# First full version of a chunked delta-rule mixer and MoE feed-forward block, hand-synchronised over five engines with a three-stage chunk pipeline

A Trainium2 kernel in raw Bass, reviewed for correctness before it was run.

## The reference

~~~python
import numpy as np
import jax
import jax.numpy as jnp
def _softmax(x, axis=-1):
    return jax.nn.softmax(x, axis=axis)
def _gelu(x):
    return jax.nn.gelu(x, approximate=True)
def _silu(x):
    return jax.nn.silu(x)
def _sigmoid(x):
    return jax.nn.sigmoid(x)
def _layernorm(x, axis=-1, eps=1e-05):
    m = jnp.mean(x, axis=axis, keepdims=True)
    v = jnp.var(x, axis=axis, keepdims=True)
    return (x - m) / jnp.sqrt(v + eps)
def _scatter_add(tgt, idx, src, axis=0):
    return tgt.at[idx].add(src)
def _segment_sum(src, seg, n):
    return jax.ops.segment_sum(src, seg, n)
kernel_name = 'mk_metaformer_d1_conv_nchw768_r4_69ce9d'
def setup_inputs(seed: int=0):
    np.random.seed(seed)
    _w = jnp.asarray
    def _rec_inputs():
        import jax
        import jax.numpy as jnp
        _gk = jax.random.key(seed)
        x = -0.0002221 + 1 * jax.random.normal(jax.random.fold_in(_gk, 1), (8, 192, 16, 16), jnp.float32)
        return x
    x = _rec_inputs()
    def _L0_conv_setup():
        import jax, jax.numpy as jnp
        import numpy as np
        CHUNK = 16
        def l2norm(x, eps=1e-06):
            return x * jax.lax.rsqrt(jnp.sum(x * x, axis=-1, keepdims=True) + eps)
        def delta_rule_chunked(q, k, v, beta):
            B, H, L, D = q.shape
            n = L // CHUNK
            def to_chunks(t):
                return jnp.moveaxis(t.reshape(B, H, n, CHUNK, *(t.shape[4:] if t.ndim > 4 else ())) if False else t.reshape(B, H, n, CHUNK, -1) if t.ndim == 4 else t.reshape(B, H, n, CHUNK), 2, 0)
            qc = jnp.moveaxis(q.reshape(B, H, n, CHUNK, D), 2, 0)
            kc = jnp.moveaxis(k.reshape(B, H, n, CHUNK, D), 2, 0)
            vc = jnp.moveaxis(v.reshape(B, H, n, CHUNK, D), 2, 0)
            bc = jnp.moveaxis(beta.reshape(B, H, n, CHUNK), 2, 0)
            strict = jnp.tril(jnp.ones((CHUNK, CHUNK), bool), -1)
            incl = jnp.tril(jnp.ones((CHUNK, CHUNK), bool))
            eye = jnp.eye(CHUNK, dtype=q.dtype)
            def step(S, inp):
                qi, ki, vi, bi = inp
                kk = jnp.einsum('bhid,bhjd->bhij', ki, ki)
                T = eye + jnp.where(strict, bi[..., :, None] * kk, 0.0)
                rhs = bi[..., None] * (vi - jnp.einsum('bhcd,bhde->bhce', ki, S))
                U = jax.scipy.linalg.solve_triangular(T, rhs, lower=True)
                qk = jnp.einsum('bhid,bhjd->bhij', qi, ki)
                O = jnp.einsum('bhcd,bhde->bhce', qi, S) + jnp.einsum('bhij,bhje->bhie', jnp.where(incl, qk, 0.0), U)
                S_new = S + jnp.einsum('bhcd,bhce->bhde', ki, U)
                return (S_new, O)
            S0 = jnp.zeros((B, H, D, D), q.dtype)
            _, O = jax.lax.scan(step, S0, (qc, kc, vc, bc))
            return jnp.moveaxis(O, 0, 2).reshape(B, H, L, D)
        key = jax.random.key(seed)
        ks = jax.random.split(key, 7)
        B, C, Hh, Ww = (8, 192, 16, 16)
        n_heads = 12
        s = 1.0 / np.sqrt(C)
        x = jax.random.normal(ks[0], (B, C, Hh, Ww), jnp.float32)
        Wq = jax.random.normal(ks[1], (C, C), jnp.float32) * s
        Wk = jax.random.normal(ks[2], (C, C), jnp.float32) * s
        Wv = jax.random.normal(ks[3], (C, C), jnp.float32) * s
        Wb = jax.random.normal(ks[4], (C, n_heads), jnp.float32) * s
        Wo = jax.random.normal(ks[5], (C, C), jnp.float32) * s
        return {'x': x, 'Wq': Wq, 'Wk': Wk, 'Wv': Wv, 'Wb': Wb, 'Wo': Wo}
    _L0_conv_all = _L0_conv_setup()
    _L0_conv_in = {k: v for k, v in _L0_conv_all.items() if k in ('Wq', 'Wk', 'Wv', 'Wb', 'Wo')}
    del _L0_conv_all
    def _L0_ffn_setup():
        import jax, jax.numpy as jnp
        import numpy as np
        B, S, D = (4, 256, 192)
        E = 8
        H = 192
        HS = 768
        TOPK_ROUTED = 2
        key = jax.random.key(seed)
        ks = jax.random.split(key, 10)
        w = lambda k, shape: jax.random.normal(k, shape, dtype=jnp.float32) * 0.02
        return {'x': jax.random.normal(ks[0], (B, S, D), dtype=jnp.float32), 'router_w': w(ks[1], (D, E)), 'w_gate': w(ks[2], (E, D, H)), 'w_up': w(ks[3], (E, D, H)), 'w_down': w(ks[4], (E, H, D)), 'ws_gate': w(ks[5], (D, HS)), 'ws_up': w(ks[6], (D, HS)), 'ws_down': w(ks[7], (HS, D)), 'sg_w': w(ks[8], (D, 1)), 'sg_b': jnp.zeros((1,), jnp.float32)}
    _L0_ffn_all = _L0_ffn_setup()
    _L0_ffn_in = {k: v for k, v in _L0_ffn_all.items() if k in ('router_w', 'w_gate', 'w_up', 'w_down', 'ws_gate', 'ws_up', 'ws_down', 'sg_w', 'sg_b')}
    del _L0_ffn_all
    return {'x': x, 'L0_conv_Wq': _L0_conv_in['Wq'], 'L0_conv_Wk': _L0_conv_in['Wk'], 'L0_conv_Wv': _L0_conv_in['Wv'], 'L0_conv_Wb': _L0_conv_in['Wb'], 'L0_conv_Wo': _L0_conv_in['Wo'], 'L0_ffn_router_w': _L0_ffn_in['router_w'], 'L0_ffn_w_gate': _L0_ffn_in['w_gate'], 'L0_ffn_w_up': _L0_ffn_in['w_up'], 'L0_ffn_w_down': _L0_ffn_in['w_down'], 'L0_ffn_ws_gate': _L0_ffn_in['ws_gate'], 'L0_ffn_ws_up': _L0_ffn_in['ws_up'], 'L0_ffn_ws_down': _L0_ffn_in['ws_down'], 'L0_ffn_sg_w': _L0_ffn_in['sg_w'], 'L0_ffn_sg_b': _L0_ffn_in['sg_b']}
def reference(x, L0_conv_Wq, L0_conv_Wk, L0_conv_Wv, L0_conv_Wb, L0_conv_Wo, L0_ffn_router_w, L0_ffn_w_gate, L0_ffn_w_up, L0_ffn_w_down, L0_ffn_ws_gate, L0_ffn_ws_up, L0_ffn_ws_down, L0_ffn_sg_w, L0_ffn_sg_b):
    import jax
    import jax.numpy as jnp
    def _L0_conv_ref(x, Wq, Wk, Wv, Wb, Wo):
        import jax, jax.numpy as jnp
        import numpy as np
        CHUNK = 16
        def l2norm(x, eps=1e-06):
            return x * jax.lax.rsqrt(jnp.sum(x * x, axis=-1, keepdims=True) + eps)
        def delta_rule_chunked(q, k, v, beta):
            B, H, L, D = q.shape
            n = L // CHUNK
            def to_chunks(t):
                return jnp.moveaxis(t.reshape(B, H, n, CHUNK, *(t.shape[4:] if t.ndim > 4 else ())) if False else t.reshape(B, H, n, CHUNK, -1) if t.ndim == 4 else t.reshape(B, H, n, CHUNK), 2, 0)
            qc = jnp.moveaxis(q.reshape(B, H, n, CHUNK, D), 2, 0)
            kc = jnp.moveaxis(k.reshape(B, H, n, CHUNK, D), 2, 0)
            vc = jnp.moveaxis(v.reshape(B, H, n, CHUNK, D), 2, 0)
            bc = jnp.moveaxis(beta.reshape(B, H, n, CHUNK), 2, 0)
            strict = jnp.tril(jnp.ones((CHUNK, CHUNK), bool), -1)
            incl = jnp.tril(jnp.ones((CHUNK, CHUNK), bool))
            eye = jnp.eye(CHUNK, dtype=q.dtype)
            def step(S, inp):
                qi, ki, vi, bi = inp
                kk = jnp.einsum('bhid,bhjd->bhij', ki, ki)
                T = eye + jnp.where(strict, bi[..., :, None] * kk, 0.0)
                rhs = bi[..., None] * (vi - jnp.einsum('bhcd,bhde->bhce', ki, S))
                U = jax.scipy.linalg.solve_triangular(T, rhs, lower=True)
                qk = jnp.einsum('bhid,bhjd->bhij', qi, ki)
                O = jnp.einsum('bhcd,bhde->bhce', qi, S) + jnp.einsum('bhij,bhje->bhie', jnp.where(incl, qk, 0.0), U)
                S_new = S + jnp.einsum('bhcd,bhce->bhde', ki, U)
                return (S_new, O)
            S0 = jnp.zeros((B, H, D, D), q.dtype)
            _, O = jax.lax.scan(step, S0, (qc, kc, vc, bc))
            return jnp.moveaxis(O, 0, 2).reshape(B, H, L, D)
        B, C, Hh, Ww = x.shape
        L = Hh * Ww
        n_heads = Wb.shape[1]
        D = C // n_heads
        t = x.reshape(B, C, L).transpose(0, 2, 1)
        def heads(z):
            return z.reshape(B, L, n_heads, D).transpose(0, 2, 1, 3)
        q = l2norm(heads(jax.nn.silu(t @ Wq)))
        k = l2norm(heads(jax.nn.silu(t @ Wk)))
        v = heads(jax.nn.silu(t @ Wv))
        beta = jax.nn.sigmoid(t @ Wb).transpose(0, 2, 1)
        o = delta_rule_chunked(q, k, v, beta)
        o = o.transpose(0, 2, 1, 3).reshape(B, L, C)
        y = o @ Wo
        out = t + y
        return out.transpose(0, 2, 1).reshape(B, C, Hh, Ww)
    def _L0_ffn_ref(x, router_w, w_gate, w_up, w_down, ws_gate, ws_up, ws_down, sg_w, sg_b):
        import jax, jax.numpy as jnp
        import numpy as np
        B, S, D = (4, 256, 192)
        E = 8
        H = 192
        HS = 768
        TOPK_ROUTED = 2
        probs = jax.nn.softmax(x @ router_w, axis=-1)
        gates, idx = jax.lax.top_k(probs, TOPK_ROUTED)
        gates = gates / jnp.sum(gates, axis=-1, keepdims=True)
        n_exp = router_w.shape[1]
        dense_g = jnp.sum(jax.nn.one_hot(idx, n_exp, dtype=x.dtype) * gates[..., None], axis=-2)
        g = jax.nn.silu(jnp.einsum('bsd,edh->bseh', x, w_gate))
        u = jnp.einsum('bsd,edh->bseh', x, w_up)
        expert_out = jnp.einsum('bseh,ehd->bsed', g * u, w_down)
        routed = jnp.einsum('bse,bsed->bsd', dense_g, expert_out)
        shared = jax.nn.silu(x @ ws_gate) * (x @ ws_up) @ ws_down
        alpha = jax.nn.sigmoid(x @ sg_w + sg_b)
        return alpha * shared + (1.0 - alpha) * routed
    def _gn(v, G=32, eps=1e-05):
        B_, C_, H_, W_ = v.shape
        g = v.reshape(B_, G, C_ // G, H_, W_)
        m = jnp.mean(g, axis=(2, 3, 4), keepdims=True)
        s = jnp.var(g, axis=(2, 3, 4), keepdims=True)
        return ((g - m) / jnp.sqrt(s + eps)).reshape(v.shape)
    def _ln_c(v, eps=1e-06):
        m = jnp.mean(v, axis=1, keepdims=True)
        s = jnp.var(v, axis=1, keepdims=True)
        return (v - m) / jnp.sqrt(s + eps)
    def _ln_t(v, eps=1e-05):
        m = jnp.mean(v, axis=-1, keepdims=True)
        s = jnp.var(v, axis=-1, keepdims=True)
        return (v - m) / jnp.sqrt(s + eps)
    def _to_tokens(v):
        B_, C_, H_, W_ = v.shape
        return v.reshape(B_, C_, H_ * W_).transpose(0, 2, 1)
    def _from_tokens(t, like):
        B_, C_, H_, W_ = like.shape
        return t.transpose(0, 2, 1).reshape(B_, C_, H_, W_)
    x = x + _L0_conv_ref(_ln_c(x), L0_conv_Wq, L0_conv_Wk, L0_conv_Wv, L0_conv_Wb, L0_conv_Wo)
    t = _to_tokens(x)
    t = t + _L0_ffn_ref(_ln_t(t), L0_ffn_router_w, L0_ffn_w_gate, L0_ffn_w_up, L0_ffn_w_down, L0_ffn_ws_gate, L0_ffn_ws_up, L0_ffn_ws_down, L0_ffn_sg_w, L0_ffn_sg_b)
    x = _from_tokens(t, x)
    return x
_drawn_inputs = setup_inputs
def setup_inputs(seed=0):
    import zlib
    import numpy as np
    out = dict(_drawn_inputs(seed))
    spreads = {}
    factors = {'L0_ffn_router_w': 8.0,
     'L0_ffn_w_gate': 8.0,
     'L0_ffn_w_up': 8.0,
     'L0_ffn_w_down': 8.0,
     'L0_ffn_ws_gate': 8.0,
     'L0_ffn_ws_up': 8.0,
     'L0_ffn_ws_down': 8.0,
     'L0_ffn_sg_w': 8.0}
    for name, (base, spread) in spreads.items():
        noise = np.random.default_rng([zlib.crc32(name.encode()), seed]).standard_normal(out[name].shape)
        drawn = base * np.exp(spread * noise) if base else spread * noise
        out[name] = jnp.asarray(drawn.astype(out[name].dtype))
    for name, factor in factors.items():
        out[name] = (out[name] * factor).astype(out[name].dtype)
    return out
~~~

## The kernel

A first version; none has passed the check yet.

The kernel runs the whole block in fp32 with explicit semaphores. It walks 16 token chunks of 128 rows (8 batches × 16 tokens) and overlaps the projections of chunk c+2, the state recurrence of chunk c, the output and router of chunk c-1, the experts of chunk c-2 and the store of chunk c-3. Keys and values are scaled by sqrt(beta), so the triangular solve becomes a plain token-by-token recurrence on VectorE. Normalised k and q go through a DRAM scratch and return broadcast over the value dimension into double-buffered `KB` and `QB`. The middle ten chunks run in a five-trip loop of two.

~~~python
import concourse.bass as bass
from concourse import mybir
from contextlib import ExitStack
F32 = mybir.dt.float32
ALU = mybir.AluOpType
ACT = mybir.ActivationFunctionType
X = mybir.AxisListType.X
NB, C, L = 8, 192, 256
NH, D = 12, 16
T = 16
NC = L // T
P = 128
C0, C1 = P, C - P
BP, BR, HP, HX = 4, 2, 6, 2
G = HP * D
E, H, HS = 8, 192, 768
UN = E + HS // H
HID = UN * H
KT = HID // P
GRP = [(0, 4), (4, 8), (8, 12), (12, 16), (16, 18)]
NG = len(GRP)
RING = 4
NQK, NVB = 2 * C, C + NH
def build(nc, x, Wq, Wk, Wv, Wb, Wo, router_w, w_gate, w_up, w_down, ws_gate, ws_up, ws_down, sg_w, sg_b, out):
    ctx = ExitStack()
    with ctx:
        def sb(name, shape):
            return ctx.enter_context(nc.sbuf_tensor(name, shape, F32))
        def sem(name):
            return ctx.enter_context(nc.semaphore(name))
        kq_dram = nc.dram_tensor("kq_scratch", [NC, 2, BP, HX, BR * T, G], F32, kind="Internal").ap()
        xT0 = sb("xT0", [C0, NB, L])
        low = sb("low", [P, UN * 2 * H])
        xT1 = low[C1:P, 0:NB * L].rearrange("c (b l) -> c b l", b=NB)
        ident = sb("ident", [P, P])
        Wp0, Wp1 = sb("Wp0", [C0, NQK + NVB]), sb("Wp1", [C1, NQK + NVB])
        Wo0, Wo1 = sb("Wo0", [C0, C]), sb("Wo1", [C1, C])
        Wr0, Wr1 = sb("Wr0", [C0, E + 1]), sb("Wr1", [C1, E + 1])
        Wu0 = sb("Wu0", [C0, UN, 2 * H])
        Wu1 = low[0:C1, :].rearrange("c (n h) -> c n h", n=UN)
        Wd = sb("Wd", [P, KT, C])
        xh = sb("xh", [P, NC, C])
        neg_half, eps6, eps5, one = sb("neg_half", [P, 1]), sb("eps6", [P, 1]), sb("eps5", [P, 1]), sb("one", [P, 1])
        sgb, neg_sgb = sb("sgb", [P, 1]), sb("neg_sgb", [P, 1])
        lower = sb("lower", [P, E, E])
        xs0, xs = sb("xs0", [C0, NB, T]), sb("xs1", [P, NB, T])
        xs1 = xs[C1:P]
        st1, mv1 = sb("st1", [P, 6]), sb("mv1", [P, 2])
        ve1, rstd1, nmr1 = sb("ve1", [P, 1]), sb("rstd1", [P, 1]), sb("nmr1", [P, 1])
        h = sb("h", [P, C])
        hT0, hT1 = sb("hT0", [C0, P]), sb("hT1", [C1, P])
        zc = sb("zc", [P, NH])
        qk = sb("qk", [P, 2, HX, HP, D])
        sq = sb("sq", [P, 2, HX, HP, D])
        v = sb("v", [P, HP, HX, D])
        ss, ez, lns, inv = sb("ss", [P, 24]), sb("ez", [P, NH]), sb("lns", [P, 36]), sb("inv", [P, 36])
        ksc = sb("ksc", [P, HX, HP])
        kqn = sb("kqn", [P, 2, HX, G])
        vn = sb("vn", [P, HP, HX, D])
        vT = sb("vT", [P, 2, HP, BR, T])
        KB = sb("KB", [P, 2, BR, T, HP, D])
        QB = sb("QB", [P, 2, BR, T, HP, D])
        Pr = sb("Pr", [P, BR, T, HP, D + 1])
        u = sb("u", [P, 2, BR, HP])
        TT = sb("TT", [P, 2, BR, HP, D])
        SH = sb("SH", [P, 2, T, BR, HP, D])
        PQ = sb("PQ", [P, T // 2 * BR * HP, D])
        oT = sb("oT", [P, HP, BR, T])
        otok = sb("otok", [P, C])
        oc0, oc1 = sb("oc0", [C0, P]), sb("oc1", [C1, P])
        st2, mv2 = sb("st2", [P, 6]), sb("mv2", [P, 2])
        ve2, rstd2, nmr2 = sb("ve2", [P, 1]), sb("rstd2", [P, 1]), sb("nmr2", [P, 1])
        h2 = sb("h2", [P, C])
        h2T0, h2T1 = sb("h2T0", [C0, 2, P]), sb("h2T1", [C1, 2, P])
        negmax, prob = sb("negmax", [P, 1]), sb("prob", [P, E + 1])
        gt, eq, rank = sb("gt", [P, E, E]), sb("eq", [P, E, E]), sb("rank", [P, E])
        sel, den, rden, coef = sb("sel", [P, E]), sb("den", [P, 2]), sb("rden", [P, 2]), sb("coef", [P, 1])
        gate = sb("gate", [P, 2, UN])
        sg, ug = sb("sg", [P, RING, H]), sb("ug", [P, RING, H])
        hid = sb("hid", [P, HID])
        hidT = sb("hidT", [P, 2, 4, P])
        res = sb("res", [P, C])
        bank = [ctx.enter_context(nc.psum_tensor(f"bank{i}", [P, 512], F32)) for i in range(8)]
        bA, bQK, bFa, bDn = bank[0], bank[1], bank[2], bank[3]
        bUp, bHt = bank[4:6], bank[6:8]
        s_x, s_wp, s_wo, s_wr, s_wu, s_wd = (sem(n) for n in ("x_in", "wp_in", "wo_in", "wr_in", "wu_in", "wd_in"))
        s_const, s_zero, s_id, s_low = sem("consts_ready"), sem("state_zero"), sem("ident_ready"), sem("lower_ready")
        s_sgb = sem("sgb_ready")
        s_chain = sem("dve_chain")
        s_pool = sem("pool_chain")
        s_act = sem("act_chain")
        s_xs, s_xT, s_st1, s_rs1, s_nm1, s_h, s_xh = (sem(n) for n in (
            "xs_ready", "xT_ready", "stats1_ready", "rstd1_ready", "nmr1_ready", "h_ready", "xh_ready"))
        s_hTp, s_hT, s_qk, s_vb, s_z, s_qks, s_vs, s_sq, s_ss, s_inv = (sem(n) for n in (
            "hT_psum_ready", "hT_ready", "qk_ready", "vb_ready", "z_ready", "qk_silu_ready", "v_silu_ready",
            "squares_ready", "norms_ready", "inv_ready"))
        s_kn, s_qn, s_vn, s_vT, s_place = (sem(n) for n in (
            "k_normed", "q_normed", "v_normed", "vT_ready", "v_placed"))
        s_scr, s_KB, s_QB = sem("scratch_written"), sem("KB_in"), sem("QB_in")
        s_state, s_pq, s_oT = sem("states_ready"), sem("states_read"), sem("o_summed")
        s_otok, s_ocp, s_oc, s_y, s_st2, s_rs2, s_nm2, s_h2 = (sem(n) for n in (
            "o_by_token", "oc_psum_ready", "oc_ready", "y_ready", "stats2_ready", "rstd2_ready", "nmr2_ready", "h2_ready"))
        s_h2Tp, s_h2T, s_lg, s_nmx, s_pr, s_gate = (sem(n) for n in (
            "h2T_psum_ready", "h2T_ready", "logits_ready", "negmax_ready", "probs_ready", "gates_ready"))
        s_up, s_ug, s_hid = sem("up_ready"), sem("unit_copied"), sem("hidden_ready")
        s_ht, s_htc, s_dg = sem("hidT_psum_ready"), sem("hidT_ready"), sem("down_group_done")
        s_res, s_outp, s_outc, s_out = sem("res_ready"), sem("outT_psum_ready"), sem("out_copied"), sem("out_written")
        block = ctx.enter_context(nc.Block())
        def chunks(eng, prologue, step):
            prologue()
            def it(c, par):
                step(c, par, dict(A=c + 2, A2=c + 1, R=c, Fa=c - 1, Fb=c - 2, Fc=c - 3))
            def edge(c):
                on = dict(A=c + 2, A2=c + 1, R=c, Fa=c - 1, Fb=c - 2, Fc=c - 3)
                step(c, c % 2, {k: n for k, n in on.items() if 0 <= n < NC})
            for c in range(4):
                edge(c)
            with eng.Fori(0, 5) as k:
                for j in range(2):
                    it(eng.snap(k * 2 + (4 + j)), j)
            for c in range(14, NC + 3):
                edge(c)
        def turn_bank(g):
            return g % 2
        def old(w, n):
            return not isinstance(n, int) or n >= 0
        @block.sync
        def _(sp):
            def scratch(a):
                sp.wait_ge(s_kn, a + 1)
                sp.wait_ge(s_qn, a + 1)
                for t in range(2):
                    for bp in range(BP):
                        sp.dma_start(kq_dram[bass.ds(a, 1), t, bp].rearrange("z x r g -> r (z x) g"),
                                     kqn[32 * bp:32 * bp + 32, t]).then_inc(s_scr, 16)
            def spread(a, par):
                sp.wait_ge(s_scr, (a + 1) * 128)
                if old(0, a if not isinstance(a, int) else a - 2):
                    sp.wait_ge(s_state, a * 2 - 2)
                sp.dma_start(KB[:, par].rearrange("p b i h d -> p (b i h d)"),
                             kq_dram[bass.ds(a, 1), 0].rearrange("z b x r g -> (z b x) (r g)").unsqueeze(1).to_broadcast(
                                 [BP * HX, D, BR * T * G])).then_inc(s_KB, 16)
                if old(0, a if not isinstance(a, int) else a - 2):
                    sp.wait_ge(s_pq, a * 2 - 2)
                sp.dma_start(QB[:, par].rearrange("p b i h d -> p (b i h d)"),
                             kq_dram[bass.ds(a, 1), 1].rearrange("z b x r g -> (z b x) (r g)").unsqueeze(1).to_broadcast(
                                 [BP * HX, D, BR * T * G])).then_inc(s_QB, 16)
            def prologue():
                sp.dma_start(xT0[:, :, :], x[:, 0:C0].rearrange("b c l -> c b l")).then_inc(s_x, 16)
                sp.dma_start(xT1[:, :, :], x[:, C0:C].rearrange("b c l -> c b l")).then_inc(s_x, 16)
                for i, w in enumerate((Wq, Wk, Wv)):
                    sp.dma_start(Wp0[:, i * C:i * C + C], w[0:C0, :]).then_inc(s_wp, 16)
                    sp.dma_start(Wp1[:, i * C:i * C + C], w[C0:C, :]).then_inc(s_wp, 16)
                sp.dma_start(Wp0[:, 3 * C:3 * C + NH], Wb[0:C0, :]).then_inc(s_wp, 16)
                sp.dma_start(Wp1[:, 3 * C:3 * C + NH], Wb[C0:C, :]).then_inc(s_wp, 16)
                scratch(0)
                spread(0, 0)
                sp.dma_start(Wo0[:, :], Wo[0:C0, :]).then_inc(s_wo, 16)
                sp.dma_start(Wo1[:, :], Wo[C0:C, :]).then_inc(s_wo, 16)
                sp.dma_start(Wr0[:, 0:E], router_w[0:C0, :]).then_inc(s_wr, 16)
                sp.dma_start(Wr1[:, 0:E], router_w[C0:C, :]).then_inc(s_wr, 16)
                sp.dma_start(Wr0[:, E:E + 1], sg_w[0:C0, :]).then_inc(s_wr, 16)
                sp.dma_start(Wr1[:, E:E + 1], sg_w[C0:C, :]).then_inc(s_wr, 16)
                sp.dma_start(sgb[:, :], sg_b.rearrange("(a n) -> a n", a=1).to_broadcast([P, 1])).then_inc(s_wr, 16)
                for half, we, ws in ((0, w_gate, ws_gate), (H, w_up, ws_up)):
                    for W, lo, hi in ((Wu0, 0, C0), (Wu1, C0, C)):
                        sp.dma_start(W[:, 0:E, half:half + H], we[:, lo:hi, :].rearrange("e c h -> c e h")).then_inc(s_wu, 16)
                        sp.dma_start(W[:, E:UN, half:half + H], ws[lo:hi, :].rearrange("c (s h) -> c s h", h=H)).then_inc(s_wu, 16)
                ke = E * H // P
                sp.dma_start(Wd[:, 0:ke, :], w_down.rearrange("e h c -> (e h) c").rearrange("(k p) c -> p k c", p=P)).then_inc(s_wd, 16)
                sp.dma_start(Wd[:, ke:KT, :], ws_down.rearrange("(k p) c -> p k c", p=P)).then_inc(s_wd, 16)
                scratch(1)
            def step(c, par, on):
                if "A2" in on:
                    spread(on["A2"], 1 - par)
                if "A" in on:
                    scratch(on["A"])
            chunks(sp, prologue, step)
            sp.wait_ge(s_outc, NC)
            sp.dma_start(out[:, 0:C0].rearrange("b c l -> c b l"), xT0[:, :, :]).then_inc(s_out, 16)
            sp.dma_start(out[:, C0:C].rearrange("b c l -> c b l"), xT1[:, :, :]).then_inc(s_out, 16)
            sp.wait_ge(s_out, 32)
        @block.tensor
        def _(pe):
            mm, tr = nc.tensor.matmul, nc.tensor.transpose
            def project(dst, a0, a1, w0, w1):
                mm(dst, a0, w0, start=True, stop=False)
                return mm(dst, a1, w1, start=False, stop=True)
            def turn(b, src):
                tr(b[:, 0:P], src[:, 0:C0], ident[:, :])
                return tr(b[0:C1, P:2 * P], src[:, C0:C], ident[:, :])
            def A_x(a):
                pe.wait_ge(s_xs, a + 1)
                if old(0, a if not isinstance(a, int) else a - 1):
                    pe.wait_ge(s_z, a)
                    pe.wait_ge(s_vs, a)
                tr(bA[:, 0:C0], xs0[:, :, :].rearrange("c b t -> c (b t)"), ident[:, :])
                tr(bA[:, C0:C], xs1.rearrange("c b t -> c (b t)"), ident[C1:P, C1:P]).then_inc(s_xT, 1)
            def A_h(a):
                pe.wait_ge(s_h, a + 1)
                pe.wait_ge(s_xh, a + 1)
                turn(bA, h).then_inc(s_hTp, 1)
            def A_proj(a, first=False):
                if first:
                    pe.wait_ge(s_wp, 8 * 16)
                pe.wait_ge(s_hT, a + 1)
                if old(0, a if not isinstance(a, int) else a - 1):
                    pe.wait_ge(s_qks, a)
                project(bQK[:, 0:NQK], hT0[:, :], hT1[:, :], Wp0[:, 0:NQK], Wp1[:, 0:NQK]).then_inc(s_qk, 1)
                project(bA[:, 0:NVB], hT0[:, :], hT1[:, :], Wp0[:, NQK:], Wp1[:, NQK:]).then_inc(s_vb, 1)
            def Fa_o(f):
                pe.wait_ge(s_otok, f + 1)
                if old(0, f if not isinstance(f, int) else f - 1):
                    pe.wait_ge(s_nmx, f)
                    pe.wait_ge(s_pr, f)
                turn(bFa, otok).then_inc(s_ocp, 1)
            def Fa_y(f, first):
                if first:
                    pe.wait_ge(s_wo, 32)
                pe.wait_ge(s_oc, f + 1)
                project(bFa[:, 0:C], oc0[:, :], oc1[:, :], Wo0[:, :], Wo1[:, :]).then_inc(s_y, 1)
            def Fa_h(f):
                pe.wait_ge(s_h2, f + 1)
                turn(bFa, h2).then_inc(s_h2Tp, 1)
            def Fa_logits(f, fp, first):
                if first:
                    pe.wait_ge(s_wr, 80)
                pe.wait_ge(s_h2T, f + 1)
                project(bFa[:, 0:E + 1], h2T0[:, fp], h2T1[:, fp], Wr0[:, :], Wr1[:, :]).then_inc(s_lg, 1)
            def Fb_up(f, fp, n, first):
                if first and n == 0:
                    pe.wait_ge(s_wu, 8 * 16)
                if n >= 2 or not isinstance(f, int) or f >= 1:
                    pe.wait_ge(s_ug, f * UN + (n - 1))
                project(bUp[n % 2][:, 0:2 * H], h2T0[:, fp], h2T1[:, fp], Wu0[:, n], Wu1[:, n]).then_inc(s_up, 1)
            def Fb_turn(f, g):
                lo, hi = GRP[g]
                pe.wait_ge(s_hid, f * UN + -(-hi * P // H))
                if g >= 2:
                    pe.wait_ge(s_htc, f * NG + (g - 1))
                elif g == 0 and (not isinstance(f, int) or f >= 1):
                    pe.wait_ge(s_htc, f * NG)
                for k in range(lo, hi):
                    last = tr(bHt[turn_bank(g)][:, (k - lo) * P:(k - lo + 1) * P], hid[:, k * P:(k + 1) * P], ident[:, :])
                last.then_inc(s_ht, 1)
            def Fb_down(f, fp, g, first):
                lo, hi = GRP[g]
                if first and g == 0:
                    pe.wait_ge(s_wd, 32)
                pe.wait_ge(s_htc, f * NG + (g + 1))
                if g == 0 and (not isinstance(f, int) or f >= 1):
                    pe.wait_ge(s_outc, f)
                for k in range(lo, hi):
                    last = mm(bDn[:, 0:C], hidT[:, turn_bank(g), k - lo, :], Wd[:, k, :], start=(k == 0), stop=(k == KT - 1))
                last.then_inc(s_dg, 1)
            def Fc_out(f):
                pe.wait_ge(s_res, f + 1)
                turn(bDn, res).then_inc(s_outp, 1)
            def step(c, par, on):
                A, Fa, Fb = on.get("A"), on.get("Fa"), on.get("Fb")
                first = isinstance(c, int)
                if "Fc" in on:
                    Fc_out(on["Fc"])
                if A is not None:
                    A_x(A)
                def up(*ns):
                    if Fb is not None:
                        for n in ns:
                            Fb_up(Fb, par, n, first and Fb == 0)
                def ht(g):
                    if Fb is not None:
                        Fb_turn(Fb, g)
                def dn(g):
                    if Fb is not None:
                        Fb_down(Fb, par, g, first and Fb == 0)
                up(0, 1, 2)
                if A is not None:
                    A_h(A)
                up(3)
                if A is not None:
                    A_proj(A)
                up(4)
                ht(0)
                up(5)
                dn(0)
                if Fa is not None:
                    Fa_o(Fa)
                up(6)
                ht(1)
                if Fa is not None:
                    Fa_y(Fa, first and Fa == 0)
                up(7)
                dn(1)
                if Fa is not None:
                    Fa_h(Fa)
                ht(2)
                up(8)
                dn(2)
                if Fa is not None:
                    Fa_logits(Fa, 1 - par, first and Fa == 0)
                up(9, 10)
                ht(3)
                up(11)
                dn(3)
                ht(4)
                dn(4)
            def prologue():
                pe.wait_ge(s_id, 2)
                for a in range(2):
                    A_x(a)
                    A_h(a)
                    A_proj(a, a == 0)
            chunks(pe, prologue, step)
        @block.scalar
        def _(act):
            f = nc.scalar.activation
            n = [0]
            def chained(ins):
                n[0] += 1
                ins.then_inc(s_act, 1)
                act.wait_ge(s_act, n[0])
            def A_xs(a):
                if old(0, a if not isinstance(a, int) else a - 1):
                    act.wait_ge(s_xT, a)
                at = a * T
                f(xs0[:, :, :], xT0[:, :, bass.ds(at, T)], ACT.Copy)
                f(xs1, xT1[:, :, bass.ds(at, T)], ACT.Copy).then_inc(s_xs, 1)
            def A_h(a):
                act.wait_ge(s_nm1, a + 1)
                f(h[:, :], bA[:, 0:C], ACT.Identity, scale=rstd1[:, 0:1], bias=nmr1[:, 0:1]).then_inc(s_h, 1)
            def A_hT(a):
                act.wait_ge(s_hTp, a + 1)
                f(hT0[:, :], bA[:, 0:P], ACT.Copy)
                f(hT1[:, :], bA[0:C1, P:2 * P], ACT.Copy).then_inc(s_hT, 1)
            def A_silu(a):
                act.wait_ge(s_qk, a + 1)
                if old(0, a if not isinstance(a, int) else a - 1):
                    act.wait_ge(s_kn, a)
                    act.wait_ge(s_qn, a)
                    act.wait_ge(s_ss, a)
                f(qk[:, 0], bQK[:, 0:C].rearrange("p (h x d) -> p x h d", h=HP, x=HX), ACT.Silu)
                f(qk[:, 1], bQK[:, C:2 * C].rearrange("p (h x d) -> p x h d", h=HP, x=HX), ACT.Silu).then_inc(s_qks, 1)
                act.wait_ge(s_vb, a + 1)
                act.wait_ge(s_z, a + 1)
                if old(0, a if not isinstance(a, int) else a - 1):
                    act.wait_ge(s_vn, a)
                f(v[:, :, :, :].rearrange("p h x d -> p (h x d)"), bA[:, 0:C], ACT.Silu).then_inc(s_vs, 1)
                act.wait_ge(s_qks, a + 1)
                f(sq[:, :, :, :, :].rearrange("p t x h d -> p (t x h d)"), qk[:, :, :, :, :].rearrange("p t x h d -> p (t x h d)"),
                  ACT.Square).then_inc(s_sq, 1)
            def A_inv(a):
                act.wait_ge(s_z, a + 1)
                chained(f(ez[:, :], zc[:, :], ACT.Exp, scale=-1.0))
                act.wait_ge(s_ss, a + 1)
                if old(0, a if not isinstance(a, int) else a - 1):
                    act.wait_ge(s_inv, a)
                f(lns[:, 24:36], ez[:, :], ACT.Ln, bias=one[:, 0:1])
                chained(f(lns[:, 0:24], ss[:, :], ACT.Ln, bias=eps6[:, 0:1]))
                if old(0, a if not isinstance(a, int) else a - 1):
                    act.wait_ge(s_kn, a)
                    act.wait_ge(s_qn, a)
                    act.wait_ge(s_vn, a)
                f(inv[:, :], lns[:, :], ACT.Exp, scale=-0.5).then_inc(s_inv, 1)
            def place(a, par, half):
                if half == 0:
                    act.wait_ge(s_vT, a + 1)
                if old(0, a if not isinstance(a, int) else a - 1):
                    act.wait_ge(s_state, a * 2 - 1 + half)
                lo = half * (T // 2)
                f(Pr[:, :, lo:lo + T // 2, :, D], vT[:, par, :, :, lo:lo + T // 2].rearrange("p h b i -> p b i h"),
                  ACT.Copy, scale=-1.0).then_inc(s_place, 1)
            def Fa_oc(q):
                act.wait_ge(s_ocp, q + 1)
                f(oc0[:, :], bFa[:, 0:P], ACT.Copy)
                f(oc1[:, :], bFa[0:C1, P:2 * P], ACT.Copy).then_inc(s_oc, 1)
            def Fa_h(q):
                act.wait_ge(s_nm2, q + 1)
                if old(0, q if not isinstance(q, int) else q - 1):
                    act.wait_ge(s_h2Tp, q)
                f(h2[:, :], xh[:, bass.ds(q, 1), :].rearrange("p z c -> p (z c)"), ACT.Identity, scale=rstd2[:, 0:1],
                  bias=nmr2[:, 0:1]).then_inc(s_h2, 1)
            def Fa_hT(q, fp):
                act.wait_ge(s_h2Tp, q + 1)
                if old(0, q if not isinstance(q, int) else q - 2):
                    act.wait_ge(s_up, q * UN - UN)
                f(h2T0[:, fp], bFa[:, 0:P], ACT.Copy)
                f(h2T1[:, fp], bFa[0:C1, P:2 * P], ACT.Copy).then_inc(s_h2T, 1)
            def Fa_exp(q):
                act.wait_ge(s_nmx, q + 1)
                if old(0, q if not isinstance(q, int) else q - 1):
                    act.wait_ge(s_gate, q)
                f(prob[:, 0:E], bFa[:, 0:E], ACT.Exp, bias=negmax[:, 0:1])
                f(prob[:, E:E + 1], bFa[:, E:E + 1], ACT.Exp, scale=-1.0, bias=neg_sgb[:, 0:1]).then_inc(s_pr, 1)
            def unit(q, fp, m):
                act.wait_ge(s_up, q * UN + (m + 1))
                if m >= RING or not isinstance(q, int) or q >= 1:
                    act.wait_ge(s_hid, q * UN + (m + 1 - RING))
                if m == 0:
                    act.wait_ge(s_gate, q + 1)
                f(sg[:, m % RING], bUp[m % 2][:, 0:H], ACT.Silu)
                f(ug[:, m % RING], bUp[m % 2][:, H:2 * H], ACT.Copy, scale=gate[:, fp, m:m + 1]).then_inc(s_ug, 1)
            def hidden(q, g):
                lo, hi = GRP[g]
                act.wait_ge(s_ht, q * NG + (g + 1))
                if g >= 2:
                    act.wait_ge(s_dg, q * NG + (g - 1))
                elif g == 0 and (not isinstance(q, int) or q >= 1):
                    act.wait_ge(s_dg, q * NG)
                w = (hi - lo) * P
                f(hidT[:, turn_bank(g)].rearrange("p k t -> p (k t)")[:, 0:w], bHt[turn_bank(g)][:, 0:w], ACT.Copy).then_inc(s_htc, 1)
            def Fc_out(q):
                act.wait_ge(s_outp, q + 1)
                at = q * T
                f(xT0[:, :, bass.ds(at, T)], bDn[:, 0:P].rearrange("c (b t) -> c b t", b=NB), ACT.Copy)
                f(xT1[:, :, bass.ds(at, T)], bDn[0:C1, P:2 * P].rearrange("c (b t) -> c b t", b=NB), ACT.Copy).then_inc(s_outc, 1)
            def step(c, par, on):
                A, Fa, Fb = on.get("A"), on.get("Fa"), on.get("Fb")
                if n[0]:
                    act.sem_clear(s_act)
                    n[0] = 0
                def units(*ms):
                    if Fb is not None:
                        for m in ms:
                            unit(Fb, par, m)
                def hT(g):
                    if Fb is not None:
                        hidden(Fb, g)
                if "R" in on:
                    place(on["R"], par, 1)
                if A is not None:
                    A_xs(A)
                if "Fc" in on:
                    Fc_out(on["Fc"])
                units(0, 1)
                if A is not None:
                    A_h(A)
                units(2)
                if A is not None:
                    A_hT(A)
                units(3)
                if A is not None:
                    A_silu(A)
                units(4)
                hT(0)
                units(5)
                if Fa is not None:
                    Fa_oc(Fa)
                units(6)
                hT(1)
                if Fa is not None:
                    Fa_h(Fa)
                if "A2" in on:
                    place(on["A2"], 1 - par, 0)
                units(7)
                if Fa is not None:
                    Fa_hT(Fa, 1 - par)
                hT(2)
                units(8)
                if A is not None:
                    A_inv(A)
                if Fa is not None:
                    Fa_exp(Fa)
                units(9, 10)
                hT(3)
                units(11)
                hT(4)
            def prologue():
                act.wait_ge(s_x, 32)
                act.wait_ge(s_const, 4)
                for a in range(2):
                    A_xs(a)
                    A_h(a)
                    A_hT(a)
                    A_silu(a)
                    A_inv(a)
                place(0, 0, 0)
                act.wait_ge(s_sgb, 1)
            chunks(act, prologue, step)
        @block.gpsimd
        def _(pool):
            tt = nc.gpsimd.tensor_tensor
            n = [0]
            def chained(ins):
                n[0] += 1
                ins.then_inc(s_pool, 1)
                pool.wait_ge(s_pool, n[0])
            def rstd(ready, a, mv, ve, out_, eps, done, used):
                pool.wait_ge(ready, a + 1)
                if old(0, a if not isinstance(a, int) else a - 1):
                    pool.wait_ge(used, a)
                chained(tt(ve[:, :], mv[:, 1:2], eps[:, :], ALU.add))
                tt(out_[:, :], ve[:, :], neg_half[:, :], ALU.pow).then_inc(done, 1)
            def A_norm(a):
                pool.wait_ge(s_inv, a + 1)
                if old(0, a if not isinstance(a, int) else a - 1):
                    pool.wait_ge(s_scr, a * 128)
                    pool.wait_ge(s_vT, a)
                tt(kqn[:, 1].rearrange("p x (h d) -> p (x h) d", d=D), qk[:, 0].rearrange("p x h d -> p (x h) d"),
                   inv[:, 0:12].unsqueeze(2).to_broadcast([P, NH, D]), ALU.mult).then_inc(s_qn, 1)
                pool.wait_ge(s_vs, a + 1)
                tt(vn[:, :, :, :].rearrange("p h x d -> p (h x) d"), v[:, :, :, :].rearrange("p h x d -> p (h x) d"),
                   inv[:, 24:36].unsqueeze(2).to_broadcast([P, NH, D]), ALU.mult).then_inc(s_vn, 1)
            def out_half(c, par, half):
                pool.wait_ge(s_state, c * 2 + (half + 1))
                if half == 0:
                    pool.wait_ge(s_QB, (c + 1) * 16)
                lo = half * (T // 2)
                tt(PQ[:, :, :].rearrange("p (i b h) d -> p i b (h d)", i=T // 2, b=BR),
                   SH[:, par, lo:lo + T // 2].rearrange("p i b h d -> p i b (h d)"),
                   QB[:, par, :, lo:lo + T // 2].rearrange("p b i h d -> p i b (h d)"), ALU.mult).then_inc(s_pq, 1)
                pool.wait_ge(s_pq, c * 2 + (half + 1))
                for w in (8, 4, 2):
                    chained(tt(PQ[:, :, 0:w], PQ[:, :, 0:w], PQ[:, :, w:2 * w], ALU.add))
                if half == 0 and old(0, c if not isinstance(c, int) else c - 1):
                    pool.wait_ge(s_otok, c)
                s = PQ[:, :, 0:2].rearrange("p (i b h) d -> p i b h d", i=T // 2, b=BR)
                tt(oT[:, :, :, lo:lo + T // 2].rearrange("p h b i -> p i b h"), s[:, :, :, :, 0], s[:, :, :, :, 1],
                   ALU.add).then_inc(s_oT, 1)
            def hidden(q, m):
                pool.wait_ge(s_ug, q * UN + (m + 1))
                if m == 0 and (not isinstance(q, int) or q >= 1):
                    pool.wait_ge(s_ht, q * NG)
                tt(hid[:, m * H:(m + 1) * H], sg[:, m % RING], ug[:, m % RING], ALU.mult).then_inc(s_hid, 1)
            def step(c, par, on):
                A, Fa, Fb, R = on.get("A"), on.get("Fa"), on.get("Fb"), on.get("R")
                if n[0]:
                    pool.sem_clear(s_pool)
                    n[0] = 0
                def units(*ms):
                    if Fb is not None:
                        for m in ms:
                            hidden(Fb, m)
                if A is not None:
                    rstd(s_st1, A, mv1, ve1, rstd1, eps6, s_rs1, s_h)
                if Fa is not None:
                    out_half(Fa, 1 - par, 1)
                units(0, 1, 2, 3, 4, 5)
                if Fa is not None:
                    rstd(s_st2, Fa, mv2, ve2, rstd2, eps5, s_rs2, s_h2)
                units(6, 7)
                if R is not None:
                    out_half(R, par, 0)
                if A is not None:
                    A_norm(A)
                units(8, 9, 10, 11)
            def prologue():
                pool.memset(ident[:, :], 0.0).then_inc(s_id, 1)
                pool.wait_ge(s_id, 1)
                pool.affine_select(out=ident[:, :], in_=ident[:, :], compare_op=ALU.not_equal, fill=1.0, base=0,
                                   pattern=[[-1, P]], channel_multiplier=1).then_inc(s_id, 1)
                for t, val in ((neg_half, -0.5), (eps6, 1e-6), (eps5, 1e-5), (one, 1.0)):
                    pool.memset(t[:, :], val).then_inc(s_const, 1)
                pool.memset(lower[:, :, :], 1.0).then_inc(s_low, 1)
                pool.wait_ge(s_low, 1)
                pool.affine_select(out=lower[:, :, :], in_=lower[:, :, :], compare_op=ALU.is_gt, fill=0.0, base=0,
                                   pattern=[[1, E], [-1, E]], channel_multiplier=0).then_inc(s_low, 1)
                pool.memset(SH[:, 1, T - 1], 0.0).then_inc(s_zero, 1)
                pool.wait_ge(s_const, 4)
                for a in range(2):
                    rstd(s_st1, a, mv1, ve1, rstd1, eps6, s_rs1, s_h)
                    A_norm(a)
            chunks(pool, prologue, step)
        @block.vector
        def _(dve):
            tt, ts = nc.vector.tensor_tensor, nc.vector.tensor_scalar
            n = [0]
            def count(ins):
                n[0] += 1
                ins.then_inc(s_chain, 1)
                return s_chain, n[0]
            def stats(src, st, mv, done):
                dve.wait_ge(*count(nc.vector.bn_stats(st[:, :], src)))
                nc.vector.bn_aggr(mv[:, :], st[:, :]).then_inc(done, 1)
            def A_stats(a):
                dve.wait_ge(s_xT, a + 1)
                if old(0, a if not isinstance(a, int) else a - 1):
                    dve.wait_ge(s_rs1, a)
                    dve.wait_ge(s_nm1, a)
                stats(bA[:, 0:C], st1, mv1, s_st1)
            def nmr(a, mv, rs, out_, rs_ready, used, done):
                dve.wait_ge(rs_ready, a + 1)
                if old(0, a if not isinstance(a, int) else a - 1):
                    dve.wait_ge(used, a)
                nc.vector.scalar_tensor_tensor(out=out_[:, :], in0=mv[:, 0:1], scalar=-1.0, in1=rs[:, :], op0=ALU.mult,
                                               op1=ALU.mult).then_inc(done, 1)
            def A_xh(a):
                dve.wait_ge(s_h, a + 1)
                tt(xh[:, bass.ds(a, 1), :].rearrange("p z c -> p (z c)"), bA[:, 0:C], h[:, :], ALU.add).then_inc(s_xh, 1)
            def A_z(a):
                dve.wait_ge(s_vb, a + 1)
                if old(0, a if not isinstance(a, int) else a - 1):
                    dve.wait_ge(s_inv, a)
                ts(zc[:, :], bA[:, C:C + NH], -40.0, None, ALU.max).then_inc(s_z, 1)
            def A_ss(a):
                dve.wait_ge(s_sq, a + 1)
                if old(0, a if not isinstance(a, int) else a - 1):
                    dve.wait_ge(s_inv, a)
                nc.vector.tensor_reduce(ss[:, :], sq[:, :, :, :, :].rearrange("p t x h d -> p (t x h) d"), X, ALU.add).then_inc(s_ss, 1)
            def A_kn(a):
                dve.wait_ge(s_inv, a + 1)
                if old(0, a if not isinstance(a, int) else a - 1):
                    dve.wait_ge(s_scr, a * 128)
                w = count(tt(ksc[:, :, :], inv[:, 12:24].rearrange("p (x h) -> p x h", x=HX),
                             inv[:, 24:36].rearrange("p (h x) -> p x h", x=HX), ALU.mult))
                dve.wait_ge(*w)
                tt(kqn[:, 0].rearrange("p x (h d) -> p (x h) d", d=D), qk[:, 1].rearrange("p x h d -> p (x h) d"),
                   ksc[:, :, :].rearrange("p x h -> p (x h)").unsqueeze(2).to_broadcast([P, NH, D]), ALU.mult).then_inc(s_kn, 1)
            def A_vT(a, par):
                dve.wait_ge(s_vn, a + 1)
                if old(0, a if not isinstance(a, int) else a - 2):
                    dve.wait_ge(s_place, a * 2 - 2)
                nc.vector.transpose(vT[:, par].rearrange("p h b i -> p (h b i)"), vn[:, :, :, :].rearrange("p h x d -> p (h x d)")).then_inc(s_vT, 1)
            def Fa_otok(q):
                dve.wait_ge(s_oT, q * 2 + 2)
                if old(0, q if not isinstance(q, int) else q - 1):
                    dve.wait_ge(s_ocp, q)
                nc.vector.transpose(otok[:, :], oT[:, :, :, :].rearrange("p h b i -> p (h b i)")).then_inc(s_otok, 1)
            def Fa_x1(q):
                dve.wait_ge(s_y, q + 1)
                if old(0, q if not isinstance(q, int) else q - 1):
                    dve.wait_ge(s_rs2, q)
                    dve.wait_ge(s_nm2, q)
                xq = xh[:, bass.ds(q, 1), :].rearrange("p z c -> p (z c)")
                dve.wait_ge(*count(tt(xq, bFa[:, 0:C], xq, ALU.add)))
                stats(xq, st2, mv2, s_st2)
            def Fa_max(q):
                dve.wait_ge(s_lg, q + 1)
                nc.vector.tensor_reduce(negmax[:, :], bFa[:, 0:E], X, ALU.max, negate=True).then_inc(s_nmx, 1)
            def Fa_gates(q, fp):
                pe_, po = prob[:, 0:E].unsqueeze(2).to_broadcast([P, E, E]), prob[:, 0:E].unsqueeze(1).to_broadcast([P, E, E])
                w = {}
                def rank1():
                    dve.wait_ge(s_pr, q + 1)
                    if old(0, q if not isinstance(q, int) else q - 2):
                        dve.wait_ge(s_ug, q * UN - UN)
                    count(tt(gt[:, :, :], po, pe_, ALU.is_gt))
                    w["eq"] = count(tt(eq[:, :, :], po, pe_, ALU.is_equal))
                    count(ts(den[:, 1:2], prob[:, E:E + 1], 1.0, None, ALU.add))
                def rank2():
                    dve.wait_ge(*w["eq"])
                    w["eq"] = count(tt(eq[:, :, :], eq[:, :, :], lower[:, :, :], ALU.mult))
                def rank3():
                    dve.wait_ge(*w["eq"])
                    w["gt"] = count(tt(gt[:, :, :], gt[:, :, :], eq[:, :, :], ALU.add))
                def rank4():
                    dve.wait_ge(*w["gt"])
                    w["rank"] = count(nc.vector.tensor_reduce(rank[:, :], gt[:, :, :], X, ALU.add))
                def pick():
                    dve.wait_ge(*w["rank"])
                    w["sel"] = count(nc.vector.scalar_tensor_tensor(out=sel[:, :], in0=rank[:, :], scalar=2.0, in1=prob[:, 0:E],
                                                                    op0=ALU.is_lt, op1=ALU.mult))
                def total():
                    dve.wait_ge(*w["sel"])
                    w["den"] = count(nc.vector.tensor_reduce(den[:, 0:1], sel[:, :], X, ALU.add))
                def recip():
                    dve.wait_ge(*w["den"])
                    w["rden"] = count(nc.vector.reciprocal(rden[:, :], den[:, :]))
                def coefs():
                    dve.wait_ge(*w["rden"])
                    w["om"] = count(ts(coef[:, :], rden[:, 1:2], -1.0, 1.0, ALU.mult, ALU.add))
                    count(ts(gate[:, fp, E:UN], one[:, 0:1].to_broadcast([P, UN - E]), rden[:, 1:2], None, ALU.mult))
                def coef2():
                    dve.wait_ge(*w["om"])
                    w["co"] = count(tt(coef[:, :], coef[:, :], rden[:, 0:1], ALU.mult))
                def last():
                    dve.wait_ge(*w["co"])
                    ts(gate[:, fp, 0:E], sel[:, :], coef[:, 0:1], None, ALU.mult).then_inc(s_gate, 1)
                return [rank1, rank2, rank3, rank4, pick, total, recip, coefs, coef2, last]
            def Fc_res(q):
                dve.wait_ge(s_dg, q * NG + NG)
                if old(0, q if not isinstance(q, int) else q - 1):
                    dve.wait_ge(s_outp, q)
                xq = xh[:, bass.ds(q, 1), :].rearrange("p z c -> p (z c)")
                tt(res[:, :], bDn[:, 0:C], xq, ALU.add).then_inc(s_res, 1)
            def step(c, par, on):
                A, A2, R, Fa, Fc = (on.get(k) for k in ("A", "A2", "R", "Fa", "Fc"))
                work = []
                if Fc is not None:
                    work += [(1, lambda: Fc_res(Fc))]
                if A2 is not None:
                    work += [(3, lambda: A_vT(A2, 1 - par))]
                if A is not None:
                    work += [(4, lambda: A_stats(A)),
                             (10, lambda: nmr(A, mv1, rstd1, nmr1, s_rs1, s_h, s_nm1)), (16, lambda: A_xh(A)),
                             (23, lambda: A_z(A)), (29, lambda: A_ss(A)), (58, lambda: A_kn(A))]
                if Fa is not None:
                    work += [(24, lambda: Fa_otok(Fa)), (31, lambda: Fa_x1(Fa)),
                             (36, lambda: nmr(Fa, mv2, rstd2, nmr2, s_rs2, s_h2, s_nm2)), (44, lambda: Fa_max(Fa))]
                    work += [(50 + i, g) for i, g in enumerate(Fa_gates(Fa, 1 - par))]
                work.sort(key=lambda w: w[0])
                def fill(slot):
                    while work and work[0][0] <= slot:
                        work.pop(0)[1]()
                if R is not None:
                    dve.wait_ge(s_KB, (c + 1) * 16)
                    Sb = [None, None]
                    for i in range(T):
                        prev = SH[:, 1 - par, T - 1] if i == 0 else SH[:, par, i - 1]
                        slot = 4 * i
                        if i % (T // 2) == 0:
                            dve.wait_ge(s_place, c * 2 + (i // (T // 2) + 1))
                            if not isinstance(c, int) or c >= 2:
                                dve.wait_ge(s_pq, c * 2 - 3 + i // (T // 2))
                        def each(fn, waits):
                            got = []
                            for br in range(BR):
                                if waits[br] is not None:
                                    dve.wait_ge(*waits[br])
                                got.append(fn(br))
                            return got
                        w = each(lambda br: count(tt(Pr[:, br, i, :, 0:D], prev[:, br], KB[:, par, br, i], ALU.mult)), Sb)
                        fill(slot)
                        w = each(lambda br: count(nc.vector.tensor_reduce(u[:, i % 2, br], Pr[:, br, i], X, ALU.add, negate=True)), w)
                        fill(slot + 1)
                        w = each(lambda br: count(tt(TT[:, i % 2, br], KB[:, par, br, i],
                                                     u[:, i % 2, br].unsqueeze(2).to_broadcast([P, HP, D]), ALU.mult)), w)
                        fill(slot + 2)
                        def grow(br):
                            ins = tt(SH[:, par, i, br], prev[:, br], TT[:, i % 2, br], ALU.add)
                            if i % (T // 2) == T // 2 - 1 and br == BR - 1:
                                ins.then_inc(s_state, 1)
                                return s_state, c * 2 + (i // (T // 2) + 1)
                            return count(ins)
                        Sb = each(grow, w)
                        fill(slot + 3)
                fill(1000)
                dve.wait_ge(s_chain, n[0]) if n[0] else None
                if R is not None:
                    dve.wait_ge(s_state, c * 2 + 2)
                if n[0]:
                    dve.sem_clear(s_chain)
                n[0] = 0
            def prologue():
                dve.wait_ge(s_const, 4)
                dve.wait_ge(s_low, 2)
                dve.wait_ge(s_zero, 1)
                for a in range(2):
                    A_stats(a)
                    nmr(a, mv1, rstd1, nmr1, s_rs1, s_h, s_nm1)
                    A_xh(a)
                    A_z(a)
                    A_ss(a)
                    A_kn(a)
                    if a == 0:
                        A_vT(0, 0)
                dve.wait_ge(s_wr, 80)
                ts(neg_sgb[:, :], sgb[:, :], -1.0, None, ALU.mult).then_inc(s_sgb, 1)
                dve.wait_ge(s_chain, n[0])
                dve.sem_clear(s_chain)
                n[0] = 0
            chunks(dve, prologue, step)
_INS = ['x', 'L0_conv_Wq', 'L0_conv_Wk', 'L0_conv_Wv', 'L0_conv_Wb', 'L0_conv_Wo', 'L0_ffn_router_w', 'L0_ffn_w_gate',
        'L0_ffn_w_up', 'L0_ffn_w_down', 'L0_ffn_ws_gate', 'L0_ffn_ws_up', 'L0_ffn_ws_down', 'L0_ffn_sg_w', 'L0_ffn_sg_b']
def kernel(**inputs):
    import numpy as _np
    import concourse.bacc as _bacc
    from concourse import mybir as _mybir
    from concourse.bass_utils import run_bass_kernel_spmd as _run
    nc = _bacc.Bacc("TRN2", target_bir_lowering=False, num_devices=1)
    arrays, args = {}, []
    for name in _INS:
        a = _np.ascontiguousarray(inputs[name])
        shape = (NB, C, L) if name == 'x' else a.shape
        a = a.reshape(shape)
        arrays[f"in_{name}_dram"] = a
        args.append(nc.dram_tensor(f"in_{name}_dram", a.shape, _mybir.dt.from_np(a.dtype), kind="ExternalInput").ap())
    o = nc.dram_tensor("out_0_dram", (NB, C, L), _mybir.dt.float32, kind="ExternalOutput").ap()
    build(nc, *args, o)
    r = _run(nc, [arrays], core_ids=[0])
    return r.results[0]["out_0_dram"].reshape(NB, C, 16, 16)
~~~

## The check

The check is the build for the chip, then a run in the instruction-level simulator with its race detector on. The run must end, and the outputs must be finite and agree with the reference within bounds. The ways it can end:

A. it passes
B. a data race: two accesses to the same memory (SBUF, PSUM or DRAM) that nothing orders, a PSUM bank conflict among them
C. a semaphore race: a wait that different increments can meet, or an increment or clear that is not ordered with a wait and can change what the wait sees
D. deadlock or hang: instructions wait on each other for ever, whether the build finds the cycle, the simulator stops, or the run times out
E. NaN or inf turns up in an output or on the way
F. wrong values: finite, but they differ from the reference by more than the check allows
G. a read of memory that was never written or still holds another tile's data, or an access out of bounds
H. the build refuses the kernel: no space, an operand or instruction that the hardware rules do not allow, or a check of the builder such as low-precision accumulation
I. the chip stops the program with an error

## The review, before the run

**Space.** The SBUF tensors add up to about 210,300 bytes per partition. The Trainium skill's SBUF page gives about 208 KiB (212,992) usable, so they fit narrowly. `xT1` and `Wu1` share `low` on disjoint partitions. Eight PSUM banks and 66 semaphores are within limits.

**Layout and maths.** These are safe:
- The 32×32 VectorE transposes put (x, e) on partitions and (b, i) on the free axis. This matches `kq_dram` read as `(z b x)` with a 16-fold broadcast.
- `u = -(sum(k'S) - v')` uses the extra column of `Pr`, and `SH` is inclusive for the output.
- `rank` with `lower` reproduces top_k ties, and coefficients (1-alpha)/den and alpha are right.
- `SH[:, 1, T - 1]` is zeroed before chunk 0.

**PSUM.** For `bA`, the order is transpose, stats, `h`, `xh`, `turn`, projection, `zc`, `v`. Each hand-over has a wait, including `s_z` before the ACT read and `s_z`/`s_vs` before the next `A_x`. `bFa`, `bDn`, `bUp` and `bHt` are also closed: `Fb_down` at g=0 waits `s_outc >= f`, and `Fb_turn` at g=0 waits `s_htc >= f*5`.

**Reuse.** These are safe:
- Ring slot m waits `s_hid >= q*12+m-3`.
- `h2T` waits `s_up >= q*12-12`, and `gate` waits `s_ug >= q*12-12`.
- `Pr` halves wait `s_state >= 2a-1+half`.
- `SH` halves wait `s_pq >= 2c-3` and `2c-2`, exactly the reads of chunk c-2.

**Deadlock.** In steady state, ACT's `place(A2, 0)` needs `s_state >= 2c+1`. VectorE reaches this at slot 31, after `A_ss` at 29, and needs nothing that ACT issues later. `Fa_h` needs `nmr` at slot 36, whose chain through `s_y` and `s_rs2` is already free. The transposes need 3, 6, 8, 11 and 12 hidden units, always issued earlier. The prologue and edges c=14 to 18 also close.

**Chain semaphores.** `s_act`, `s_pool` and `s_chain` have one engine as both incrementer and waiter. Every increment is waited on before `sem_clear`, including over the back edge.

**DMA semaphores.** The weight semaphores and `s_x` are waited only at full totals. `s_scr` is too: `spread(a)` waits `(a+1)*128` before `scratch(a+1)` is issued, and `scratch(a)` cannot start until `A_norm(a)` and `A_kn(a)` have passed their `a*128` waits.

`s_KB` and `s_QB` differ. VectorE waits `dve.wait_ge(s_KB, (c + 1) * 16)`. SP issues the `KB` load of chunk c+1 after `s_scr >= (c+2)*128` and `s_state >= 2c`. The latter says only that chunk c-1 is finished, and neither wait says that VectorE has passed its wait for `KB` of chunk c.

The load of chunk c+1 can therefore be in flight before VectorE has passed the wait. At c=0 even the `s_state` guard is absent: `spread(1)` can increment while the wait for 16 is pending, so either load can satisfy it.

`s_QB` has the same shape. `out_half(c, par, 0)` waits `(c+1)*16`, while QB(c+1) needs only `s_pq >= 2c`.

Issue on one queue does not repair this. The Trainium skill's DMA page says completion is not FIFO per issuing engine and asks for one semaphore per in-flight slot. Two semaphores each, chosen by `par`, would make every wait a full total. A detector that lets one queue's DMAs complete only in order would not object, and that is the main way this version survives.

**Build doubts.** The spread pairs a [128, 3072] destination with an [8, 16, 3072] source. `ALU.pow` is used in a GpSimd `tensor_tensor`. `wait_ge` takes register expressions inside `Fori`.

**Least trust:** the single `s_KB` and `s_QB` semaphores over two buffers in flight.

A 27%, B 8%, C 44%, D 4%, E 1%, F 4%, G 2%, H 9%, I 1%

Forecast: C.

## The result

The version failed with a semaphore race.

~~~text
SemaphoreRace: SP (I-103) increments semaphore 137:KB_in from 16 to 32 and is not ordered after DVE (I-3146)'s wait for it >= 16, which can be met by SP (I-73) (incremented it to 16) and also by this update: on hardware the wait may pass after either.
~~~

## The repair

A later version passed the same check. Against the failing version:

~~~diff
--- before.py
+++ after.py
@@ -96,7 +96,8 @@
             "squares_ready", "norms_ready", "inv_ready"))
         s_kn, s_qn, s_vn, s_vT, s_place = (sem(n) for n in (
             "k_normed", "q_normed", "v_normed", "vT_ready", "v_placed"))
-        s_scr, s_KB, s_QB = sem("scratch_written"), sem("KB_in"), sem("QB_in")
+        s_scr = sem("scratch_written")
+        s_KB, s_QB = [sem("KB_in_even"), sem("KB_in_odd")], [sem("QB_in_even"), sem("QB_in_odd")]
         s_state, s_pq, s_oT = sem("states_ready"), sem("states_read"), sem("o_summed")
         s_otok, s_ocp, s_oc, s_y, s_st2, s_rs2, s_nm2, s_h2 = (sem(n) for n in (
             "o_by_token", "oc_psum_ready", "oc_ready", "y_ready", "stats2_ready", "rstd2_ready", "nmr2_ready", "h2_ready"))
@@ -122,6 +123,8 @@
                 edge(c)
         def turn_bank(g):
             return g % 2
+        def loads(c, par):
+            return c * 8 + (16 - 8 * par)
         def old(w, n):
             return not isinstance(n, int) or n >= 0
         @block.sync
@@ -139,12 +142,12 @@
                     sp.wait_ge(s_state, a * 2 - 2)
                 sp.dma_start(KB[:, par].rearrange("p b i h d -> p (b i h d)"),
                              kq_dram[bass.ds(a, 1), 0].rearrange("z b x r g -> (z b x) (r g)").unsqueeze(1).to_broadcast(
-                                 [BP * HX, D, BR * T * G])).then_inc(s_KB, 16)
+                                 [BP * HX, D, BR * T * G])).then_inc(s_KB[par], 16)
                 if old(0, a if not isinstance(a, int) else a - 2):
                     sp.wait_ge(s_pq, a * 2 - 2)
                 sp.dma_start(QB[:, par].rearrange("p b i h d -> p (b i h d)"),
                              kq_dram[bass.ds(a, 1), 1].rearrange("z b x r g -> (z b x) (r g)").unsqueeze(1).to_broadcast(
-                                 [BP * HX, D, BR * T * G])).then_inc(s_QB, 16)
+                                 [BP * HX, D, BR * T * G])).then_inc(s_QB[par], 16)
             def prologue():
                 sp.dma_start(xT0[:, :, :], x[:, 0:C0].rearrange("b c l -> c b l")).then_inc(s_x, 16)
                 sp.dma_start(xT1[:, :, :], x[:, C0:C].rearrange("b c l -> c b l")).then_inc(s_x, 16)
@@ -503,7 +506,7 @@
             def out_half(c, par, half):
                 pool.wait_ge(s_state, c * 2 + (half + 1))
                 if half == 0:
-                    pool.wait_ge(s_QB, (c + 1) * 16)
+                    pool.wait_ge(s_QB[par], loads(c, par))
                 lo = half * (T // 2)
                 tt(PQ[:, :, :].rearrange("p (i b h) d -> p i b (h d)", i=T // 2, b=BR),
                    SH[:, par, lo:lo + T // 2].rearrange("p i b h d -> p i b (h d)"),
@@ -692,7 +695,7 @@
                     while work and work[0][0] <= slot:
                         work.pop(0)[1]()
                 if R is not None:
-                    dve.wait_ge(s_KB, (c + 1) * 16)
+                    dve.wait_ge(s_KB[par], loads(c, par))
                     Sb = [None, None]
                     for i in range(T):
                         prev = SH[:, 1 - par, T - 1] if i == 0 else SH[:, par, i - 1]
~~~

## Which parts matter

Each of these was run through the same check:

- only the part of the repair at lines 125 to 125 (from `def old(w, n):`) of the failing version: failed with a semaphore race, as before

## Why

**The fault.** One semaphore counts the loads of both `KB` buffers. `spread` ends its K load with `.then_inc(s_KB, 16)` whichever buffer `par` selects. VectorE opens chunk c with `dve.wait_ge(s_KB, (c + 1) * 16)`. The count says how much DMA completion has arrived, not which load it came from.

**How the message comes about.** The values identify the trips. The wait for 16 is the one with c = 0. The update from 0 to 16 (I-73) is the first K load, `spread(0, 0)` in SP's prologue. The update from 16 to 32 (I-103) is the second K load, issued at c = 0 by `spread(on["A2"], 1 - par)` with `A2` = 1.

- For a = 1, `old(0, a if not isinstance(a, int) else a - 2)` tests -1, so `sp.wait_ge(s_state, a * 2 - 2)` is not emitted.
- What remains is `sp.wait_ge(s_scr, (a + 1) * 128)`, that is 256. It follows from `scratch(1)`, which needs `s_kn` and `s_qn` at 2.
- On VectorE, `A_kn(1)` lies in the prologue, ahead of the wait on `s_KB`. So SP can issue the second load, and that load can increment, while VectorE has not passed its wait for 16.

Nothing puts the second increment after that wait, so either load can meet it. This is what the tool says.

**Later chunks.** `spread(c+1)` there waits for `s_state` at 2c. VectorE produces that value at the end of chunk c-1, before its `s_KB` wait for chunk c. The same gap is therefore open on every later trip that issues a next load (c up to 14). `s_QB` has it too: QB of c+1 waits for `s_pq` at 2c, while Pool's half 0 of chunk c waits for `(c + 1) * 16`. The message names only `KB_in`.

**The repair.** `s_KB` and `s_QB` become pairs, indexed by `par` at both increments and both waits. `loads(c, par)` gives 8c + 16 for even c and 8c + 8 for odd c: 16, 16, 32, 32, up to 128 at c = 15. That is 16 times the number of loads made so far into that buffer, and it also works on the register value inside `Fori`.

The next increment of `s_KB[par]` after chunk c comes from the load of chunk c+2. That load waits for `s_state` at 2(c+2) - 2 = 2c + 2, which VectorE reaches only at the end of chunk c, after its own wait. For `s_QB[par]`, `s_pq` at 2c + 2 is Pool's half-1 read of chunk c, which comes after its half-0 wait. The waits that already protect the buffers now also order the semaphores. This is a cure: each wait can be met only by the load it is meant for.

**Parts.** Only the definition of `loads` was run alone. It failed as before, as it must, because nothing calls it there. The declarations, increments, waits and the function work together.

**Not settled.** Splitting `s_KB` alone was not run. By the same argument `s_QB` should then be reported, but no run shows it. It is also not shown whether making SP wait for load c to land before issuing load c+1 would satisfy the checker. That would leave the next increment unordered with VectorE's wait, but ordered after every increment that the wait counts.

## On a chip

It could do harm if the two loads overlap: the Trainium skill's DMA page says that partial completions of two DMAs sharing a semaphore can add up to the awaited count, and it reports stale reads from this on trn2. If the broadcast source is carried with its outer dim of 8, that page's rule for the engine count gives 8 engines. The sequencer would then post 8 at once for each load, so if the two loads overlapped, 8 + 8 would meet the wait for 16 before any data has landed.

## The review in hindsight

The review was right, in both letter and place. The deciding step was to ask what each SP guard proves rather than whether a guard exists: "The latter says only that chunk c-1 is finished". It then checked the edge trip, "At c=0 even the `s_state` guard is absent: `spread(1)` can increment while the wait for 16 is pending". That is the pair of instructions the tool names. Its proposed remedy, "Two semaphores each, chosen by `par`", is the repair that passed.

It kept 27% for a pass, mainly on the chance that a detector which "lets one queue's DMAs complete only in order would not object". The message shows that this checker objects although both loads are issued by SP. The build doubts (broadcast source, `ALU.pow`, register waits) were not borne out, since the build reached the simulator and the passing version's diff leaves those lines alone, apart from choosing a semaphore by `par` and taking the two wait thresholds from `loads(c, par)`.

## What to carry to other kernels

When a double-buffered DMA load counts on one semaphore, find what orders load n+1's increment after the consumer's wait for load n, or after load n's full increment. A guard that protects the buffer (its previous reader is done) usually refers to an earlier trip and does not order this. With one semaphore per buffer, the buffer-reuse wait can do both jobs: check that its signal comes from the engine that waits for the load, after that wait, and that the threshold counts only that buffer's loads. Check the first trips separately, because conditional guards are often missing there.
